# A change to a kernel

A Trainium2 kernel in raw Bass for eight cores. Each change is traced through the code before it is run; then its result is given, and at the end why.

## The inputs

From the reference program:

~~~python
kernel_name = 'mk_prb_d1_jaxref_1024_7a6278'
def setup_inputs(seed: int = 0):
    np.random.seed(seed)
    _w = jnp.asarray
    def _L0_attn_setup():
        import jax, jax.numpy as jnp
        import numpy as np
        LN_EPS = 1e-05
        key = jax.random.key(seed)
        ks = jax.random.split(key, 6)
        B, L, H, N = (4, 4096, 1024, 64)
        x = jax.random.normal(ks[0], (B, L, H), dtype=jnp.float32)
        gamma = jnp.ones((H,), dtype=jnp.float32)
        beta = jnp.zeros((H,), dtype=jnp.float32)
        LR = jax.random.normal(ks[1], (N,), dtype=jnp.float32)
        LI = jax.random.normal(ks[2], (N,), dtype=jnp.float32)
        CR = jax.random.normal(ks[3], (H, N), dtype=jnp.float32)
        CI = jax.random.normal(ks[4], (H, N), dtype=jnp.float32)
        D = jax.random.normal(ks[5], (H,), dtype=jnp.float32)
        return {'x': x, 'gamma': gamma, 'beta': beta, 'LR': LR, 'LI': LI, 'CR': CR, 'CI': CI, 'D': D}
    _L0_attn_in = _L0_attn_setup()
    def _L0_ffn_setup():
        import jax, jax.numpy as jnp
        import numpy as np
        B, S, H = (4, 2048, 1024)
        F = 4096
        E = 8
        JITTER_EPS = 0.01
        def _sparse_mixer_top2(scores, jitter_eps):
            vals, idx = jax.lax.top_k(scores, 2)
            neg_inf = -jnp.inf
            m1 = vals[:, :1]
            factor1 = jnp.maximum(jnp.abs(scores), m1)
            mask1 = (m1 - scores) / factor1 > 2 * jitter_eps
            p1 = jax.nn.softmax(jnp.where(mask1, neg_inf, scores), axis=-1)
            mult1 = jnp.take_along_axis(p1, idx[:, :1], axis=-1)[:, 0]
            m2 = vals[:, 1:2]
            factor2 = jnp.maximum(jnp.abs(scores), m2)
            mask2 = (m2 - scores) / factor2 > 2 * jitter_eps
            top1_onehot = jnp.arange(scores.shape[-1])[None, :] == idx[:, :1]
            s2 = jnp.where(top1_onehot, neg_inf, scores)
            p2 = jax.nn.softmax(jnp.where(mask2, neg_inf, s2), axis=-1)
            mult2 = jnp.take_along_axis(p2, idx[:, 1:2], axis=-1)[:, 0]
            return (mult1, mult2, idx)
        key = jax.random.key(seed)
        k0, k1, k2, k3, k4 = jax.random.split(key, 5)
        hidden_states = jax.random.normal(k0, (B, S, H), dtype=jnp.float32)
        gate_w = jax.random.normal(k1, (E, H), dtype=jnp.float32) * 0.02
        w1 = jax.random.normal(k2, (E, F, H), dtype=jnp.float32) * 0.02
        w2 = jax.random.normal(k3, (E, H, F), dtype=jnp.float32) * 0.02
        w3 = jax.random.normal(k4, (E, F, H), dtype=jnp.float32) * 0.02
        return {'hidden_states': hidden_states, 'gate_w': gate_w, 'w1': w1, 'w2': w2, 'w3': w3}
    _L0_ffn_in = _L0_ffn_setup()
    _d = {
        "L0_attn_x": _L0_attn_in["x"],
        "L0_attn_gamma": _L0_attn_in["gamma"],
        "L0_attn_beta": _L0_attn_in["beta"],
        "L0_attn_LR": _L0_attn_in["LR"],
        "L0_attn_LI": _L0_attn_in["LI"],
        "L0_attn_CR": _L0_attn_in["CR"],
        "L0_attn_CI": _L0_attn_in["CI"],
        "L0_attn_D": _L0_attn_in["D"],
        "L0_ffn_gate_w": _L0_ffn_in["gate_w"],
        "L0_ffn_w1": _L0_ffn_in["w1"],
        "L0_ffn_w2": _L0_ffn_in["w2"],
        "L0_ffn_w3": _L0_ffn_in["w3"],
    }
    _x0 = _d["L0_attn_x"]
    _d["L0_attn_x"] = jax.random.normal(jax.random.fold_in(jax.random.key(seed), 1), (1, 16384, 1024), dtype=_x0.dtype)
    del _x0
    return _d
~~~

## The kernel

This version passes the check below. Parts that the changes do not touch are left out, as marked.

~~~python
import math
import numpy as np
import concourse.bass as bass
import concourse.mybir as mybir
from concourse.bass_utils import run_bass_kernel_spmd
F32 = mybir.dt.float32
BF16 = mybir.dt.bfloat16
I32 = mybir.dt.int32
AF = mybir.ActivationFunctionType
OP = mybir.AluOpType
H = 1024
L = 16384
NCORE = 8
LC = L // NCORE
T = 128
NOWN = LC // T
NPRE = (L - LC) // T
GRP = 16
NGRP = NPRE // GRP
NPAIR = NPRE // 2
CAP = 576
# ... lines 22 to 24 left out
TILE_ROWS = (128, 128, 128, 128, 64)
NTT = len(TILE_ROWS)
FULL = 4 * T
# ... lines 28 to 34 stand in the diff
FAR_SLOT = 32
NST = 64
E = 8
F = 4096
NF = F // 128
NBLK = 24
NSLOT = 40
EPS = 1e-5
JIT2 = 0.02
TWO_PI = float(np.float32(2.0 * math.pi))
TWO_PI_ERR = float(np.float64(TWO_PI) - 2.0 * math.pi)
# ... lines 46 to 59 stand in the diff
    places = []
    for s in range(E * NSLOT):
# ... lines 62 to 90 left out
    slot = last + 1
    y_slot = []
    for i in range(2 * NOWN + 1):
        pe.setdefault(slot, []).append(("half", i))
        if i > 0:
            e = slot if slot % NSLOT >= NF else slot + 1
            act.setdefault(e, []).append(("y", i - 1))
            y_slot.append(e)
# ... lines 99 to 105 stand in the diff
            last = put("u", (j + 1, h), 0)
        slot = last if last % NSLOT >= NF else last + 1
    pool = {}
    for j in range(NOWN):
# ... lines 110 to 113 left out
        else:
            i = r // 2 + 9
            i = 13 if i < 13 else i
            where, ready = (q, i), q * NSLOT + 2 * (i - 9) + 2
            if i >= NBLK:
# ... lines 119 to 125 stand in the diff
    d_x = nc.dram_tensor("x_shift", [L, H], F32, kind="ExternalInput").ap()
    d_mask = nc.dram_tensor("mask_pre", [128, NPRE], F32, kind="ExternalInput").ap()
    d_xt = nc.dram_tensor("x_ownT", [NXT, 128, 4096], F32, kind="ExternalInput").ap()
    d_gw = nc.dram_tensor("gate_w", [128, 64], F32, kind="ExternalInput").ap()
    d_w13 = nc.dram_tensor("w13", [E, 16, 128, 4096], F32, kind="ExternalInput").ap()
    d_w2 = nc.dram_tensor("w2", [E, 8, 128, 4096], F32, kind="ExternalInput").ap()
    d_c = nc.dram_tensor("C_rows", [128, 1024], F32, kind="ExternalInput").ap()
# ... lines 133 to 136 left out
    d_out = nc.dram_tensor("out", [LC + CAP, H], F32, kind="ExternalOutput").ap()
    d_xn = nc.dram_tensor("xn_rows", [LC + CAP, H], BF16, kind="Internal").ap()
    d_list = nc.dram_tensor("expert_lists", [E * LSTR + CAP, 2], F32, kind="Internal").ap()
    DVE_STEPS, PE_STEPS, ACT_STEPS, POOL_STEPS = plan()
    A = nc.alloc_sbuf_tensor
    RINGF = A("RINGF", [128, 8 * 2048], F32)
    HTF = A("HTF", [128, 16 * CAP], F32)
    XT = A("XT", [128, 8 * CAP], BF16)
    ROWB = A("ROWB", [128, NTT * H], BF16)
    YBB = A("YBB", [128, NTT * H], F32)
# ... lines 147 to 149 left out
    ENTRY = A("ENTRY", [128, NOWN * 4], F32)
    SLOTI = A("SLOTI", [128, 2 * NOWN], I32)
    PASSI = A("PASSI", [128, 64], I32)
# ... lines 153 to 159 stand in the diff
    OWNS = A("OWNS", [128, 64], F32)
    PST = A("PST", [128, 64], F32)
# ... lines 162 to 164 left out
    WRK = A("WRK", [128, 4608], F32)
# ... lines 166 to 168 left out
    RING = [RINGF[:, i * 2048:(i + 1) * 2048].bitcast(BF16) for i in range(8)]
    HT = HTF[:, :].bitcast(BF16)
    ROWS = [ROWB[:, i * H:(i + 1) * H] for i in range(NTT)]
    YB = [YBB[:, i * H:(i + 1) * H] for i in range(NTT)]
    TT = XPX[:, :].bitcast(BF16)[:, 0:3 * H]
    CC = XPX[:, :].bitcast(BF16)[:, 3 * H:5 * H]
# ... lines 175 to 181 stand in the diff
    SB = [SSB[:, i * 512:(i + 1) * 512] for i in range(3)]
    R1, NB1, R2 = (OWNS[:, i * 16:(i + 1) * 16] for i in range(3))
    WB = WRK[:, :].bitcast(BF16)
    XP = [GB, BB, WRK[:, 0:H], WRK[:, H:2 * H]]
# ... lines 186 to 193 stand in the diff
    RP = GBB[:, :]
    KF = GBB[:, 0:H]
    PTMP = WRK[:, 0:H]
    C1F = WRK[:, H:2 * H]
    CSTG = SSB[:, 0:H]
# ... lines 199 to 201 left out
    FAF, FBF, FP, LK, ONESF = (WRK[:, 3904 + i * 128:4032 + i * 128] for i in range(5))
    GATEF = WRK[:, 4544:4608]
    ONEHOT, BEFORE, ONES = (ROUTEB[:, i * 128:(i + 1) * 128] for i in range(3))
    RSC = [RSCB[:, i * 128:(i + 1) * 128] for i in range(10)]
    SCORES, ORDER, KEEP2, NEAR2 = (SSB[:, 1024 + i * 128:1152 + i * 128] for i in range(4))
    GATEC, GSUM, ANG = X0[:, 0:64], X0[:, 64:72], X0[:, 72:200]
# ... lines 208 to 210 left out
    CONSTI, CONSTF = X0[:, 504:532].bitcast(I32), X0[:, 532:560]
# ... lines 212 to 215 left out
    CHUNKW = X0[:, 856:976].bitcast(BF16)
    PICK = X0[:, 1024:2048].bitcast(BF16)
    PS = [nc.alloc_psum_tensor(f"PSF{i}", [128, 512], F32) for i in range(8)]
    LA, LB, LQR, LQS, SGN, WCOL, NPI, PAR = (LAM[:, i:i + 1] for i in range(8))
    TMP = [LAM[:, 8 + i:9 + i] for i in range(11)]
    def pow_a(k):
        return LAM[:, 20 + k:21 + k]
# ... lines 223 to 269 left out
        scale = o3(R1).broadcast_to([128, NOWN, E])
# ... lines 271 to 365 left out
        for step in (1, 2, 4):
# ... lines 367 to 429 left out
    def own_scales(v, lo, hi):
# ... lines 431 to 440 left out
        v.tensor_mul(OT[:, 0:n], OV[:, 0:n], OY[:, 0:n])
# ... lines 442 to 455 stand in the diff
            v.tensor_mul(TMP[1], pow_s(k), pow_s(k))
            v.scalar_tensor_tensor(pow_s(k + 1), pow_a(k), 2.0, pow_s(k), OP.mult, OP.mult)
# ... lines 458 to 460 left out
    def unit_column(v, col, top):
        v.memset(col[0:64], top)
        v.memset(col[64:128], 1.0 - top)
# ... lines 464 to 484 left out
    cur = [0, 1, 2]
    def advance(v, h, k, add):
        src, dst = SB[cur[h]], SB[cur[2]]
# ... lines 488 to 491 left out
        cur[h], cur[2] = cur[2], cur[h]
        return v.drain()
    SEM_NAMES = (
# ... lines 495 to 499 left out
        "lags", "taps_mm", "taps", "wave_tr", "resp_mm", "resp_ev",
# ... lines 501 to 507 stand in the diff
        "adds_settled", "adds_done") + tuple("tail_%d" % q for q in range(E + NX)) \
        + ("extra_list",) + tuple("own_x_%d" % j for j in range(NOWN // 2)) \
# ... lines 510 to 512 left out
    sm = {n: nc.alloc_semaphore(n) for n in SEM_NAMES}
    def unit(q, f, c):
        return (q * NF + f) * 2 + c
# ... lines 516 to 518 left out
        return q * 16 + 2 * n + pair + 1
# ... lines 520 to 531 stand in the diff
        return sm["list_in" if q < E else "extra_list"]
    def lists_in(q):
        return 16 * E if q < E else 16 * (q - E + 1)
# ... lines 535 to 540 left out
    def entry(eng, reg, col):
        eng.reg_load(reg, PASSI[0:1, col:col + 1])
        return reg
    def in_order(eng, reg, body, i=0):
# ... lines 545 to 548 left out
    def load_list(eng, q, row):
        rows = d_list[row:row + NTT * T, :] if isinstance(row, int) else d_list[bass.ds(row, NTT * T), :]
        eng.dma_start(out=LISTB[:, q * 2 * NTT:(q + 1) * 2 * NTT].rearrange("p (t w) -> p t w", w=2),
                      in_=rows.rearrange("(t p) w -> p t w", p=128)).then_inc(list_sem(q), 16)
# ... lines 553 to 581 stand in the diff
        def prefix_loads(kind, first, count):
            for c in range(count):
                if c >= NXP:
                    sp.wait_ge(sm[kind + "_x"], c - NXP + 1)
                sp.dma_start(out=XP[c % NXP], in_=d_x[(first + c) * T:(first + c + 1) * T, :]).then_inc(
                    sm["%s_in_%d" % (kind, c % NXP)], 16)
            sp.wait_ge(sm[kind + "_x"], count)
        sp.wait_ge(sm["far"], 1)
# ... lines 590 to 592 left out
        sp.dma_start(out=GB, in_=d_gamma.unsqueeze(0).partition_broadcast(128)).then_inc(sm["gb_in"], 16)
        sp.dma_start(out=BB, in_=d_beta.unsqueeze(0).partition_broadcast(128)).then_inc(sm["gb_in"], 16)
        for j in range(NOWN):
            if j >= 2:
                sp.wait_ge(sm["u_rdy"], 2 * (j - 1))
            sp.dma_start(out=NR[j % 2], in_=d_xn[j * T:(j + 1) * T, :]).then_inc(sm["nr_%d" % (j % 2)], 16)
        sp.wait_ge(sm["extra_tab"], 1)
        def extra(sp, i):
            load_list(sp, E + i, sp.value_load(PASSI[0:1, 48 + i:49 + i]))
# ... lines 602 to 609 stand in the diff
        sp.wait_ge(sm["adds_settled"], E)
    def gpsimd_prog(g):
        g.dma_start(out=DROW, in_=d_D.unsqueeze(0)).then_inc(sm["d_in"], 16)
        g.dma_start(out=MASKB[:], in_=d_mask).then_inc(sm["mask_in"], 16)
# ... lines 614 to 620 stand in the diff
        g.affine_select(IDF[:], IDF[:], [[-1, 128]], OP.is_equal, 0.0, base=0,
                        channel_multiplier=1).then_inc(sm["ident_done"], 1)
        g.affine_select(IDB[:], IDB[:], [[-1, 128]], OP.is_equal, 0.0, base=0,
                        channel_multiplier=1).then_inc(sm["ident_done"], 1)
        g.affine_select(BEFORE, BEFORE, [[1, 128]], OP.is_gt, 0.0, base=0,
                        channel_multiplier=-1).then_inc(sm["order_mat"], 1)
        ids = ENTRY[:, :].bitcast(I32).rearrange("p (j k w) -> p j k w", k=2, w=2)
        for k in range(2):
            g.iota(ids[:, :, k, 0:1], [[T, NOWN], [1, 1]], base=0, channel_multiplier=1).then_inc(sm["token_ids"], 1)
        g.iota(XROW[:, 0:32], [[256, 16], [1, 2]], base=0, channel_multiplier=2)
        g.iota(XROW[:, 32:48], [[256, 8], [1, 2]], base=0, channel_multiplier=2).then_inc(sm["token_ids"], 1)
# ... lines 632 to 636 left out
        def load_block(q, i, e):
            b = q * NBLK + i
            was, wi = (b - 8) // NBLK, (b - 8) % NBLK
            if b >= 8 and wi < 16:
                g.wait_ge(sm["gu_mm"], unit(was, 2 * wi + 1, 1) + 1)
            elif b >= 8:
                g.wait_ge(sm["dn_mm"], down_pair(was, wi - 16, 1))
            if b < 8:
                g.wait_ge(sm["sc_mm"], b // 2 + 1)
            if e is not None:
                src = d_w13[e, i] if i < 16 else d_w2[e, i - 16]
                g.dma_start(out=RING[b % 8], in_=src).then_inc(ring_sem(b), 16)
                return
            table = (d_w13 if i < 16 else d_w2).rearrange("e i p (h c) -> (e i p h) c", h=2)
            for h in range(2):
                c = (q - E) * 2 * NBLK + 2 * i + h
                g.indirect_dma_start(
                    out=RING[b % 8][:, h * 2048:(h + 1) * 2048], out_offset=None, in_=table,
                    in_offset=bass.IndirectOffsetOnAxis(ap=XROW[:, c:c + 1], axis=0)).then_inc(ring_sem(b), 16)
        def gather_rows(q):
            if q == 0:
                g.wait_ge(sm["ids0"], 1)
# ... lines 659 to 664 stand in the diff
                if q > 0:
                    at = LISTB[0:n, (q * NTT + t) * 2:(q * NTT + t) * 2 + 1].bitcast(I32)
# ... lines 667 to 682 left out
        def settle_adds(q):
# ... lines 684 to 686 left out
            g.sem_inc(sm["adds_settled"], 1)
        own_added = [0]
        def add_ready(q, i):
            for j in POOL_STEPS.get((q, i), ()):
                g.wait_ge(sm["y_ev"], 2 * (j + 1))
                g.dma_start(out=d_out[j * T:(j + 1) * T, :], in_=YT[j % 2],
                            accum_op=OP.add).then_inc(sm["y_add_%d" % (j % 2)], 16)
                own_added[0] += 1
        def settle_own():
            for b in range(2):
# ... lines 697 to 709 stand in the diff
        started = 8
        for n in range(2 * NOWN):
# ... lines 712 to 719 left out
        g.wait_ge(sm["scattered"], 16 * 2 * NOWN)
# ... lines 721 to 723 left out
        for q in range(E):
            for i in range(NBLK):
                add_ready(q, i)
                if q > 0 or i >= started:
# ... lines 728 to 735 stand in the diff
                    gather_rows(q + 1)
# ... lines 737 to 750 left out
        in_order(g, nx, extra)
# ... lines 752 to 758 stand in the diff
        s.wait_ge(sm["lam_in"], 16)
# ... lines 760 to 764 left out
        s.activation(FA, FAF, AF.Identity)
        s.activation(FB, FBF, AF.Identity)
# ... lines 767 to 774 stand in the diff
        def normal(j):
            s.wait_ge(sm["own_st"], sum(1 for lo, hi in STATS if lo <= j))
            b = j % OWN_ROWS
            if j >= OWN_ROWS:
                s.wait_ge(sm["xn_st_%d" % b], 16 * (j // OWN_ROWS))
            s.activation(OWNROW[b], XOWN[j], AF.Identity, bias=NB1[:, j:j + 1],
# ... lines 781 to 786 stand in the diff
        s.wait_ge(sm["pass_tab"], 1)
        nx = s.alloc_register("extra_passes")
        far = s.alloc_register("far_groups")
        def norm(kind, n):
# ... lines 791 to 794 left out
            s.activation(NB[k], XP[n % NXP], AF.Identity, bias=PST[:, 44 + k:45 + k],
                         scale=PST[:, 40 + k:41 + k]).then_inc(sm[kind + "_x"], 1)
        def far_groups():
            for n in range(NFAR):
                norm("far", n)
# ... lines 800 to 818 left out
        def between(slot):
            for step, n in ACT_STEPS.get(slot, ()):
# ... lines 821 to 824 left out
                if step == "y":
# ... lines 826 to 828 left out
                        s.wait_ge(sm["y_add_%d" % (j % 2)], 16 * (j // 2))
# ... lines 830 to 836 stand in the diff
            n = TILE_ROWS[k]
            w = (q * NTT + k) * 2 + 1
            return s.activation(YB[k][0:n, qq * 256:(qq + 1) * 256], down_out(qq, k), AF.Identity,
                                scale=LISTB[0:n, w:w + 1])
        def experts(s, q):
            for f in range(NF):
                for c in range(2):
                    u = unit(q, f, c)
                    s.wait_ge(sm["gu_mm"], u + 1)
# ... lines 846 to 849 left out
                                 AF.Silu).then_inc(sm["silu"], 1)
# ... lines 851 to 865 stand in the diff
                            weigh(q, qq, k).then_inc(sm["dn_ev"], 1)
# ... lines 867 to 873 left out
    def tensor_prog(t):
# ... lines 875 to 920 left out
        far = t.alloc_register("far_groups")
# ... lines 922 to 933 left out
        def inverse(i, flipped):
            t.wait_ge(sm["prod"], i + 1)
# ... lines 936 to 947 stand in the diff
            u = UB[j % 2][:, h * 512:(h + 1) * 512]
            t.wait_ge(sm["u_rdy"], 2 * j + h + 1)
            if 0 < i < 2 * NOWN - 1:
                t.wait_ge(sm["st_ev"], min(i, 2 * NOWN - 2))
            t.matmul(PS[4][:, :], FA, u, start=True, stop=True, skip_group_check=True)
            mm = t.matmul(PS[5][:, :], FB, u, start=True, stop=True, skip_group_check=True)
            if j + 1 < NOWN:
                mm = t.matmul(PS[6][:, :], A1T, u, start=True, stop=True, skip_group_check=True)
            mm.then_inc(sm["fwd_mm"], 1)
        def prefix_pair(kind, p):
            for c in (2 * p, 2 * p + 1):
# ... lines 959 to 963 left out
                for h in range(2):
# ... lines 965 to 972 stand in the diff
                t.wait_ge(sm["c_in"], 16)
# ... lines 974 to 984 left out
            if step == "gm":
# ... lines 986 to 988 left out
                for i in range(GRP):
                    mm = t.matmul(PS[6][:, 256:256 + NGRP], ATAB[:, i * 128:(i + 1) * 128], masks[:, i, :],
                                  start=(i == 0), stop=(i == GRP - 1), skip_group_check=True)
                mm.then_inc(sm["gm_mm"], 1)
            if step == "taps":
                t.wait_ge(sm["lags"], 1)
                t.wait_ge(sm["cs_ev"], 2)
                t.matmul(PS[4 + n][:, :], LK, C1F[:, n * 512:(n + 1) * 512], start=True,
                         stop=True).then_inc(sm["taps_mm"], 1)
# ... lines 998 to 1006 stand in the diff
                    table_step(step, n)
                if step == "pair":
                    prefix_pair("pre", n)
                if step == "half":
                    if n > 0:
                        inverse(n - 1, flipped)
# ... lines 1013 to 1020 stand in the diff
        def gate_up_unit(q, f, c, n):
            b = q * NBLK + f // 2
            u = unit(q, f, c)
            o = CHUNK[c][0]
            for m in range(2):
                for hc in range(8):
                    w = ((f % 2) * 16 + m * 8 + hc) * 128
                    mm = t.matmul(PS[unit_bank(u) + m][:, 0:n], RING[b % 8][:, w:w + 128],
# ... lines 1029 to 1031 left out
        def gate_up(q):
            for f in range(NF):
# ... lines 1034 to 1036 left out
                for c in range(2):
# ... lines 1038 to 1055 left out
                    with t.Else():
                        with t.If_cmp(rows, MIDWIDTH, comp_op="IS_LE"):
                            gate_up_unit(q, f, c, MIDWIDTH - CHUNK[c][0]).then_inc(sm["gu_mm"], 1)
                        with t.Else():
                            gate_up_unit(q, f, c, CHUNK[c][1]).then_inc(sm["gu_mm"], 1)
                if q < E:
                    between(q * NSLOT + f, NTT * (q + 1))
        def project(q, n, k):
            b = q * NBLK + 16 + n
            rows_k = TILE_ROWS[k]
            for i in range(16):
                f = (n % 2) * 16 + i
                opens = f == 0 and k % 2 == 0
                mm = t.matmul(down_out(n // 2, k), HT[:, f * CAP + k * T:f * CAP + k * T + rows_k],
# ... lines 1070 to 1080 stand in the diff
                b = q * NBLK + 16 + n
                qq = n // 2
                t.wait_ge(ring_sem(b), ring_full(b))
                if n == 0:
                    t.wait_ge(sm["gmul"], unit(q, NF - 1, 0) + 1)
                if n == 1:
                    t.wait_ge(sm["gmul"], unit(q, NF - 1, 1) + 1)
                if n % 2 == 0 and qq >= 2:
                    t.wait_ge(sm["dn_ev"], 16 * q + 4 * (qq - 1))
                if q < E:
                    with t.If_ne(wide, 0):
                        short_tile(q, n)
                    if n % 2 == 1:
                        with t.Else():
                            t.sem_inc(sm["tail_mm"], 1)
                else:
                    short_tile(q, n)
                for pair in range(2):
                    if n == 0 and pair == 1:
                        t.wait_ge(sm["gmul"], unit(q, NF - 1, 1) + 1)
                    if n % 2 == 0 and qq >= 1 and pair == 0:
                        t.wait_ge(sm["tail_ev"], 4 * q + qq)
                    if n % 2 == 0 and qq >= 1 and pair == 1:
# ... lines 1104 to 1109 stand in the diff
                        t.wait_ge(sm["y_ev"], done)
                    flip_rows(t, q + 1, FLIPS.index(n))
# ... lines 1112 to 1132 left out
    def vector_prog(v):
# ... lines 1134 to 1210 left out
        def own_stats(lo, hi):
            for j in range(lo, hi):
                v.wait_ge(sm["own_x_%d" % (j // 2)], 32)
                v.bn_stats(BSO[:, j * 12:j * 12 + 6], XOWN[j][:, 0:512])
                v.bn_stats(BSO[:, j * 12 + 6:j * 12 + 12], XOWN[j][:, 512:1024])
            v.drain()
            for j in range(lo, hi):
                v.bn_aggr(MVO[:, 2 * j:2 * j + 2], BSO[:, j * 12:j * 12 + 12])
            v.drain()
            own_scales(v, lo, hi).then_inc(sm["own_st"], 1)
# ... lines 1221 to 1237 left out
        v.drain().then_inc(sm["flag"], 1)
        own_stats(*STATS[1])
# ... lines 1240 to 1252 stand in the diff
        first_places(v, RSC[8]).then_inc(sm["places"], 1)
        for half in range(2):
# ... lines 1255 to 1260 left out
        v.drain().then_inc(sm["far"], 1)
        near_tops(v).then_inc(sm["nears"], 1)
        far = v.alloc_register("far_groups")
# ... lines 1264 to 1307 left out
        def far_groups():
            for p in range(NFAR // 2):
                for k in range(4):
                    pair_step("far", "stat%d" % k, p)
                if p % 8 == 7:
# ... lines 1313 to 1339 stand in the diff
                if n == 0:
                    v.tensor_copy(FP[0:64, 0:1], LA[0:64])
                    v.tensor_copy(FP[64:128, 0:1], LB[64:128])
                    v.drain()
                for k in range(n, min(n + 2, 7)):
                    double(v, FP, 0, 1 << k, 1 << k, k)
            if step == "lags":
# ... lines 1347 to 1356 stand in the diff
                v.tensor_copy(PST[:, 48:48 + NGRP], PS[6][:, 256:256 + NGRP]).then_inc(sm["gm_ev"], 1)
# ... lines 1358 to 1364 left out
            if step == "kfd":
                v.wait_ge(sm["d_in"], 16)
                v.tensor_add(KF[0:1], KF[0:1], DROW)
# ... lines 1368 to 1374 stand in the diff
                if step == "group":
                    group_step("pre", 0, n, NGRP - 1)
                if step == "affine":
                    if n == 0:
                        v.wait_ge(sm["gb_in"], 32)
                    hs = slice(n * 512, (n + 1) * 512)
                    src, dst = SB[cur[n]], SB[cur[2]]
# ... lines 1382 to 1386 left out
                if step == "u":
                    j, h = n
                    hs = slice(h * 512, (h + 1) * 512)
# ... lines 1390 to 1392 left out
                    v.scalar_tensor_tensor(tmp, NR[j % 2][:, hs], R2[:, j:j + 1], GB[:, hs], OP.mult, OP.mult)
# ... lines 1394 to 1424 stand in the diff
                    o, n = CHUNK[c]
                    v.tensor_mul(HT[:, f * CAP + o:f * CAP + o + n],
                                 SILT[:, (u % 2) * 320:(u % 2) * 320 + n],
# ... lines 1428 to 1434 stand in the diff
                    take_rows(q + 1, FLIPS.index(k))
# ... lines 1436 to 1512 left out
~~~

## The check

Each version is built for the chip and then run in the instruction-level simulator with its race detector on. The run must end, and the outputs must be finite and agree with the reference within bounds. A version can fail by a data race, a semaphore race, a deadlock, NaN or inf, wrong values, a read of memory that it has not written, or a refusal by the build. The simulator fills memory that was never written with NaN and refuses most reads of bytes that still belong to an earlier tile.

## Change 1, to the kernel above

~~~diff
--- before.py
+++ after.py
@@ -28,7 +28,7 @@
 NX = 7
 NXT = 4
 OWN_ROWS = 9
-STATS = ((0, 8), (8, 14), (14, 16))
+STATS = ((0, 8), (8, 12), (12, 16))
 FLIPS = (1, 2, 3, 4, 5)
 NXP = 4
 NFAR = NPRE - GRP
@@ -46,14 +46,16 @@
 HALF_PI = 0.5 * math.pi
 PI_C = float(np.float32(math.pi))
 MAGIC = float(0x5F3759DF)
-DVE_TABLES = {2: ("c1f", 0), 3: ("c1f", 1), 4: ("cc", 0), 5: ("rp", 0), 6: ("rp", 2), 7: ("rp", 4), 8: ("rp", 6),
-              9: ("rp", 8), 10: ("rp", 9), 11: ("rp", 10), 12: ("fp", 0), 13: ("fp", 2), 14: ("fp", 4), 15: ("fp", 6),
-              16: ("lags", 0), 18: ("gm", 0), 21: ("kf", 0), 22: ("kfd", 0)}
-PE_TABLES = {1: ("cs", 0), 13: ("rpt", 0), 14: ("rpt", 1), 17: ("gm", 0), 18: ("taps", 0), 19: ("taps", 1),
-             24: ("resp", 0), 25: ("resp", 1), 26: ("resp", 2), 27: ("resp", 3)}
-ACT_TABLES = {15: ("pow", 0), 16: ("pow", 2), 26: ("resp", 0), 28: ("resp", 1)}
+DVE_TABLES = {2: ("c1f_a", 0), 3: ("c1f_b", 0), 4: ("c1f_a", 1), 5: ("c1f_b", 1), 6: ("cc_1", 0), 7: ("cc_2", 0),
+              8: ("rp_0", 0), 9: ("rp", 0), 10: ("rp", 2), 11: ("rp", 4), 12: ("rp_one", 6), 13: ("rp_one", 7),
+              14: ("rp_one", 8), 15: ("rp_lo", 9), 16: ("rp_hi", 9), 17: ("rp_lo", 10), 18: ("rp_hi", 10),
+              19: ("fp", 0), 20: ("fp", 2), 21: ("fp", 4), 22: ("fp", 6), 23: ("lags", 0), 25: ("gm", 0),
+              28: ("kf", 0), 29: ("kfd", 0)}
+PE_TABLES = {1: ("cs", 0), 19: ("rpt", 0), 20: ("rpt", 1), 24: ("gm", 0), 25: ("taps", 0), 26: ("taps", 1),
+             29: ("resp", 0), 30: ("resp", 1)}
+ACT_TABLES = {21: ("pow", 0), 22: ("pow", 2), 30: ("resp", 0), 31: ("resp", 1)}
 def room(slot):
-    if slot <= FAR_SLOT:
+    if slot < FAR_SLOT + 5:
         return 0
     return 1 if slot % NSLOT < NF else 2
 def plan():
@@ -99,7 +101,7 @@
         if i == 2 * NOWN:
             break
         j, h = i // 2, i % 2
-        for name in ("prod_a", "prod_b", "prod_s"):
+        for name in ("prod_a", "prod_b", "prod_c", "prod_s", "prod_t"):
             last = put(name, i, slot + 1)
         if j + 1 < NOWN:
             put("state", i, 0)
@@ -119,7 +121,7 @@
                 where, ready = (q + 1, i - NBLK), e
         pool.setdefault(where, []).append(j)
         assert j + 2 >= NOWN or ready + 2 <= y_slot[2 * (j + 2)], (j, ready, y_slot[2 * (j + 2)])
-    assert slot < E * NSLOT
+    assert slot < E * NSLOT and min(pool) >= (1, 7)
     return steps, pe, act, pool
 def build_program():
     nc = bass.Bass("TRN2", target_bir_lowering=False)
@@ -153,7 +155,7 @@
     XROW = A("XROW", [128, NX * 48], I32)
     LISTB = A("LISTB", [128, (E + NX) * NTT * 2], F32)
     ATAB = A("ATAB", [128, GRP * 128], BF16)
-    FT = A("FT", [128, 8 * 128], BF16)
+    FT = A("FT", [128, 6 * 128], BF16)
     XPX = A("XPX", [128, 3584], F32)
     GBB = A("GBB", [128, 2 * H], F32)
     SSB = A("SSB", [128, 3 * 512], F32)
@@ -175,7 +177,7 @@
     XOWN = [HTF[:, i * H:(i + 1) * H] for i in range(9)] + YB + [XPX[:, 2560:3584], WRK[:, 2048:3072]]
     XTG = [RINGF[:, g * 4096:(g + 1) * 4096] for g in range(NXT)]
     X0 = XT[:, :].bitcast(F32)
-    A1T, FA, FB, IA, IAN, IB, GP, GQ = (FT[:, i * 128:(i + 1) * 128] for i in range(8))
+    A1T, FA, FB, IA, IB, GS = (FT[:, i * 128:(i + 1) * 128] for i in range(6))
     T1, T2, T4 = (TT[:, i * H:(i + 1) * H] for i in range(3))
     C1, C2 = CC[:, 0:H], CC[:, H:2 * H]
     GB, BB = GBB[:, 0:H], GBB[:, H:2 * H]
@@ -186,8 +188,8 @@
     NB = [WB[:, 4096 + i * H:4096 + (i + 1) * H] for i in range(4)]
     NR = [WB[:, i * H:(i + 1) * H] for i in range(2)]
     UB = [WB[:, 2048 + i * H:2048 + (i + 1) * H] for i in range(2)]
-    PR = [WB[:, 4096 + i * 512:4096 + (i + 1) * 512] for i in range(4)]
-    PQ = [WB[:, 6144 + i * 512:6144 + (i + 1) * 512] for i in range(2)]
+    EVEN, ODD, STATE = (WB[:, 4096 + i * 512:4096 + (i + 1) * 512] for i in range(3))
+    PT = [WRK[:, 2816:3328], XPX[:, 2560:3072], XPX[:, 3072:3584]]
     YT = [ATAB[:, :].bitcast(F32), WRK[:, 3584:4608]]
     OWNROW = ROWS + [GBB[:, :].bitcast(BF16)[:, i * H:(i + 1) * H] for i in range(OWN_ROWS - NTT)]
     SCT = XPX[:, 1024:1536]
@@ -442,14 +444,17 @@
         v.drain()
         v.tensor_mul(R2[:, js], OT[:, 0:n], OY[:, 8:8 + n])
         return v.drain()
-    def double(v, tab, lo, hi, m, k):
-        src, dst = tab[:, lo:lo + m], tab[:, hi:hi + m]
-        t = PTMP[:, 0:m]
+    def double_cross(v, tab, lo, m, k):
+        src, t = tab[:, lo:lo + m], PTMP[:, 0:m]
         v.tensor_scalar(t[0:64], src[64:128], pow_s(k)[0:64], None, OP.mult)
         v.tensor_scalar(t[64:128], src[0:64], pow_s(k)[64:128], None, OP.mult)
         v.drain()
-        v.scalar_tensor_tensor(dst, src, pow_a(k), t, OP.mult, OP.add)
-        v.drain()
+    def double_sum(v, tab, lo, hi, m, k):
+        v.scalar_tensor_tensor(tab[:, hi:hi + m], tab[:, lo:lo + m], pow_a(k), PTMP[:, 0:m], OP.mult, OP.add)
+        v.drain()
+    def double(v, tab, lo, hi, m, k):
+        double_cross(v, tab, lo, m, k)
+        double_sum(v, tab, lo, hi, m, k)
     def square_powers(v):
         for k in range(11):
             v.tensor_mul(TMP[0], pow_a(k), pow_a(k))
@@ -501,7 +506,7 @@
         "flag", "flag_mm", "far", "pre_st", "pre_x", "pre_mm", "pre_grp",
         "far_st", "far_x", "far_mm", "far_grp", "gb_in",
         "nr_0", "nr_1", "u_rdy", "fwd_mm", "prod", "st_ev", "inv_mm", "y_ev", "y_add_0", "y_add_1",
-        "base_0", "base_1", "base_2", "base_3", "list_in", "row_0", "row_1", "row_2", "row_3", "row_4",
+        "base", "list_in", "row_0", "row_1", "row_2", "row_3", "row_4",
         "xt_tr", "xt_ev",
         "ring_0", "ring_1", "ring_2", "ring_3", "ring_4", "ring_5", "ring_6", "ring_7",
         "gu_mm", "silu", "gmul", "dn_mm", "dn_ev", "tail_mm", "tail_ev", "added",
@@ -520,12 +525,10 @@
     def down_bank(qq, j):
         return (3 * qq + j) % 4
     def down_out(qq, k):
-        n = TILE_ROWS[k]
-        bank = PS[down_bank(qq, 0 if k == 4 else 1 + k // 2)]
-        return bank[0:n, (k % 2) * 256:(k % 2) * 256 + 256]
-    BASE = ((14, 15, 0, 1, 2), (3, 4, 5), (6, 7, 8), (9, 10, 11, 12, 13))
-    def base_stored(eng, part):
-        eng.wait_ge(sm["base_%d" % part], 16 * len(BASE[part]))
+        bank = PS[down_bank(qq, 1 + k // 2)]
+        return bank[:, (k % 2) * 256:(k % 2) * 256 + 256]
+    def short_out(qq, odd):
+        return PS[down_bank(qq, 0)][64 * odd:64 * odd + 64, 0:256]
     def flip_bank(q, k):
         return PS[2 if q == 0 and k % 2 == 1 else 7][:, :].bitcast(BF16)
     def list_sem(q):
@@ -553,29 +556,30 @@
     def sync_prog(sp):
         sp.dma_start(out=GATEF, in_=d_gw).then_inc(sm["gate_in"], 16)
         def load_own(j):
-            sp.dma_start(out=XOWN[j], in_=d_x[(NPRE + j) * T:(NPRE + j + 1) * T, :]).then_inc(sm["own_x_%d" % (j // 2)], 16)
-        for j in range(8):
+            sp.dma_start(out=XOWN[j], in_=d_x[(NPRE + j) * T:(NPRE + j + 1) * T, :]).then_inc(
+                sm["own_x_%d" % (j // 2)], 16)
+        for j in range(12):
             load_own(j)
         for g in range(NXT):
             sp.dma_start(out=XTG[g], in_=d_xt[g]).then_inc(sm["xt_in_%d" % g], 16)
         sp.wait_ge(sm["empty_ids"], 1)
         sp.wait_ge(sm["empty_w"], 1)
         sp.dma_start(out=d_list.rearrange("(c s) w -> c (s w)", s=CAP), in_=EMPTY).then_inc(sm["empty_stored"], 16)
-        for j in range(8, NOWN):
+        for j in range(12, NOWN):
             load_own(j)
+        for j in range(NOWN):
+            b = j % OWN_ROWS
+            sp.wait_ge(sm["own_n"], j + 1)
+            sp.dma_start(out=d_xn[j * T:(j + 1) * T, :], in_=OWNROW[b]).then_inc(sm["xn_st_%d" % b], 16)
         sp.wait_ge(sm["pad_zero"], 1)
         for t in range(NTT):
             n = TILE_ROWS[t]
             sp.dma_start(out=d_xn[LC + t * T:LC + t * T + n, :],
                          in_=CC[0:n, 0:H]).then_inc(sm["pad_stored"], 16)
         for j in range(NOWN):
-            b = j % OWN_ROWS
-            sp.wait_ge(sm["own_n"], j + 1)
-            sp.dma_start(out=d_xn[j * T:(j + 1) * T, :], in_=OWNROW[b]).then_inc(sm["xn_st_%d" % b], 16)
-        for part in range(4):
-            for j in BASE[part]:
-                sp.wait_ge(sm["own_x_%d" % (j // 2)], 32)
-                sp.dma_start(out=d_out[j * T:(j + 1) * T, :], in_=XOWN[j]).then_inc(sm["base_%d" % part], 16)
+            sp.wait_ge(sm["gu_mm"], unit(0, 3 * j // 2 + 1, 1) + 1)
+            sp.dma_start(out=d_out[j * T:(j + 1) * T, :],
+                         in_=d_x[(NPRE + j) * T:(NPRE + j + 1) * T, :]).then_inc(sm["base"], 16)
         sp.wait_ge(sm["resp_mm"], 4)
         nx = sp.alloc_register("extra_passes")
         far = sp.alloc_register("far_groups")
@@ -602,8 +606,7 @@
             sp.wait_ge(list_sem(E + i), lists_in(E + i))
         in_order(sp, nx, extra)
         sp.wait_ge(sm["adds_done"], 1)
-        for part in range(4):
-            base_stored(sp, part)
+        sp.wait_ge(sm["base"], 16 * NOWN)
         for b in range(2):
             sp.wait_ge(sm["y_add_%d" % b], 16 * NOWN // 2)
         sp.wait_ge(sm["added"], 64 * E)
@@ -614,7 +617,7 @@
         g.iota(ANG[:, :].bitcast(I32), [[1, 128]], base=0, channel_multiplier=0)
         g.iota(CONSTI[:, 0:6], [[T, 6]], base=1, channel_multiplier=0)
         g.iota(CONSTI[:, 6:22], [[1, NOWN]], base=0, channel_multiplier=0)
-        g.iota(CONSTI[:, 22:27], [[T, 5]], base=LC, channel_multiplier=1)
+        g.iota(CONSTI[:, 22:27], [[T, 5]], base=0, channel_multiplier=1)
         g.iota(CONSTI[:, 27:28], [[1, 1]], base=0, channel_multiplier=1)
         g.iota(KI32[:, 0:1], [[1, 1]], base=0, channel_multiplier=1).then_inc(sm["index_done"], 1)
         g.wait_ge(sm["ident_ones"], 1)
@@ -659,6 +662,8 @@
             else:
                 g.wait_ge(list_sem(q), lists_in(q))
                 g.wait_ge(sm["xt_tr"], NTT * q)
+            if q == 1:
+                g.wait_ge(sm["pad_stored"], 16 * NTT)
             for t in range(NTT):
                 n = TILE_ROWS[t]
                 at = IDS0[0:n, t:t + 1]
@@ -697,13 +702,11 @@
                 if own_added[0] > b:
                     g.wait_ge(sm["y_add_%d" % b], 16 * ((own_added[0] - b + 1) // 2))
         g.wait_ge(sm["own_x_%d" % (NOWN // 2 - 1)], 32)
-        for i in range(3):
-            load_block(0, i, 0)
+        load_block(0, 0, 0)
         for b in range(OWN_ROWS):
             g.wait_ge(sm["xn_st_%d" % b], 16 * len(range(b, NOWN, OWN_ROWS)))
-        g.wait_ge(sm["pad_stored"], 16 * NTT)
         gather_rows(0)
-        for i in range(3, 8):
+        for i in range(1, 8):
             load_block(0, i, 0)
         g.wait_ge(sm["empty_stored"], 16)
         g.wait_ge(sm["entries"], 1)
@@ -728,8 +731,7 @@
                     load_block(q, i, q)
                 if i == 7 and q > 0:
                     if q == 1:
-                        for part in range(4):
-                            base_stored(g, part)
+                        g.wait_ge(sm["base"], 16 * NOWN)
                     settle_own()
                     add_rows(q - 1)
                 if i == (started if q == 0 else 7) and q + 1 < E:
@@ -752,7 +754,6 @@
         g.drain().then_inc(sm["adds_done"], 1)
     def scalar_prog(s):
         s.dma_start(out=LAM[:, 8:10], in_=d_lam).then_inc(sm["lam_in"], 16)
-        s.dma_start(out=CSTG, in_=d_c).then_inc(sm["c_in"], 16)
         s.wait_ge(sm["angles"], 1)
         s.activation(FAF, FP, AF.Sin, bias=NPI, scale=TWO_PI / 256.0)
         s.activation(FBF, LK, AF.Sin, bias=NPI, scale=TWO_PI / 256.0).then_inc(sm["waves"], 1)
@@ -767,8 +768,6 @@
         s.activation(IA, FAF, AF.Identity, scale=WCOL)
         s.wait_ge(sm["wave_tr"], 1)
         s.activation(IB, PS[6][:, 128:256], AF.Identity, scale=WCOL)
-        s.drain()
-        s.activation(IAN, IA, AF.Identity, scale=-1.0)
         s.wait_ge(sm["lam_ang"], 1)
         s.activation(TMP[0], TMP[5], AF.Sin)
         s.activation(TMP[1], TMP[6], AF.Sin).then_inc(sm["lam_sin"], 1)
@@ -781,6 +780,7 @@
                          scale=R1[:, j:j + 1]).then_inc(sm["own_n"], 1)
         for j in range(NOWN):
             normal(j)
+        s.dma_start(out=CSTG, in_=d_c).then_inc(sm["c_in"], 16)
         s.wait_ge(sm["nears"], 1)
         s.activation(RSC[2], RSC[2], AF.Exp)
         s.activation(NEAR2, NEAR2, AF.Exp).then_inc(sm["near_exp"], 1)
@@ -830,7 +830,6 @@
                     s.activation(YT[j % 2][:, h * 512:(h + 1) * 512], PS[7][:, :],
                                  AF.Identity).then_inc(sm["y_ev"], 1)
             if slot == FAR_SLOT:
-                base_stored(s, 0)
                 with s.If_ne(entry(s, far, 60), 0):
                     far_groups()
         def weigh(q, qq, k):
@@ -851,15 +850,11 @@
                 if q < E:
                     between(q * NSLOT + f)
             s.wait_ge(list_sem(q), lists_in(q))
-            if q == 0:
-                base_stored(s, 3)
-            else:
+            if q > 0:
                 s.wait_ge(sm["adds_settled"], q)
             for n in range(8):
                 qq = n // 2
                 if n % 2 == 1:
-                    s.wait_ge(sm["tail_mm"], 4 * q + qq + 1)
-                    weigh(q, qq, 4).then_inc(sm["tail_ev"], 1)
                     for pair in range(2):
                         s.wait_ge(sm["dn_mm"], down_pair(q, n, pair))
                         for k in (2 * pair, 2 * pair + 1):
@@ -936,12 +931,9 @@
             if i > 0:
                 t.wait_ge(sm["y_ev"], i)
             t.wait_ge(sm["xt_ev"], flipped)
-            t.matmul(PS[7][:, :], GP, PQ[0], start=True, stop=False, skip_group_check=True)
-            t.matmul(PS[7][:, :], GQ, PQ[1], start=False, stop=False, skip_group_check=True)
-            t.matmul(PS[7][:, :], IA, PR[0], start=False, stop=False, skip_group_check=True)
-            t.matmul(PS[7][:, :], IAN, PR[1], start=False, stop=False, skip_group_check=True)
-            t.matmul(PS[7][:, :], IB, PR[2], start=False, stop=False, skip_group_check=True)
-            t.matmul(PS[7][:, :], IB, PR[3], start=False, stop=True,
+            t.matmul(PS[7][:, :], GS, STATE, start=True, stop=False, skip_group_check=True)
+            t.matmul(PS[7][:, :], IA, EVEN, start=False, stop=False, skip_group_check=True)
+            t.matmul(PS[7][:, :], IB, ODD, start=False, stop=True,
                      skip_group_check=True).then_inc(sm["inv_mm"], 1)
         def forward(i):
             j, h = i // 2, i % 2
@@ -965,8 +957,8 @@
                     mm = t.matmul(PS[4 + h][:, :], a, NB[c % 4][:, h * 512:(h + 1) * 512], start=(i == 0),
                                   stop=(i == GRP - 1), skip_group_check=True)
             mm.then_inc(sm[kind + "_mm"], 1)
-        def far_groups():
-            for p in range(NFAR // 2):
+        def far_group(g):
+            for p in range(8 * g, 8 * g + 8):
                 prefix_pair("far", p)
         def table_step(step, n):
             if step == "cs":
@@ -998,9 +990,9 @@
             if step == "resp":
                 t.wait_ge(sm["taps"], 1)
                 t.wait_ge(sm["gm_ev"], 1)
-                h = n // 2
-                t.matmul(PS[4 + n][:, :], FAF if n % 2 == 0 else FBF, KF[:, h * 512:(h + 1) * 512], start=True,
-                         stop=True).then_inc(sm["resp_mm"], 1)
+                for k in range(2):
+                    t.matmul(PS[4 + 2 * n + k][:, :], FAF if k == 0 else FBF, KF[:, n * 512:(n + 1) * 512], start=True,
+                             stop=True).then_inc(sm["resp_mm"], 1)
         def between(slot, flipped):
             for step, n in PE_STEPS.get(slot, ()):
                 if step in ("cs", "rpt", "gm", "taps", "resp"):
@@ -1013,8 +1005,10 @@
                     if n < 2 * NOWN:
                         forward(n)
             if slot == FAR_SLOT:
-                with t.If_ne(entry(t, far, 60), 0):
-                    far_groups()
+                entry(t, far, 60)
+                for g in range(NGRP - 1):
+                    with t.If_ne(far, 0):
+                        far_group(g)
         inverses = []
         for slot in range(E * NSLOT):
             inverses.append(sum(1 for k in range(slot) for step, n in PE_STEPS.get(k, ()) if step == "half" and n > 0))
@@ -1070,11 +1064,19 @@
                               RING[b % 8][:, i * 256:(i + 1) * 256],
                               start=opens, stop=(f == NF - 1), skip_group_check=True)
             return mm
+        def project_short(q, n):
+            b = q * NBLK + 16 + n
+            for i in range(16):
+                f = (n % 2) * 16 + i
+                mm = t.matmul(short_out(n // 2, f % 2), HT[:, f * CAP + FULL:f * CAP + CAP],
+                              RING[b % 8][:, i * 256:(i + 1) * 256],
+                              start=(f < 2), stop=(f >= NF - 2), skip_group_check=True)
+            return mm
         def short_tile(q, n):
             if n % 2 == 0:
-                project(q, n, 4)
+                project_short(q, n)
             else:
-                project(q, n, 4).then_inc(sm["tail_mm"], 1)
+                project_short(q, n).then_inc(sm["tail_mm"], 1)
         def down_projection(q):
             flipped = NTT * (q + 1)
             for n in range(8):
@@ -1104,6 +1106,8 @@
                         t.wait_ge(sm["dn_ev"], 16 * q + 4 * (qq - 1) + 2)
                     project(q, n, 2 * pair)
                     project(q, n, 2 * pair + 1).then_inc(sm["dn_mm"], 1)
+                if q == 0 and n == FLIPS[0]:
+                    t.wait_ge(sm["resp_ev"], 2)
                 if q + 1 < E and n in FLIPS:
                     done = inverses[q * NSLOT + NF + n]
                     if done > 0:
@@ -1240,13 +1244,13 @@
         v.wait_ge(sm["sc_mm"], NXT)
         v.tensor_copy(SCT, PS[5][:, :])
         v.drain().then_inc(sm["sc_flat"], 1)
+        own_stats(*STATS[2])
         v.wait_ge(sm["empty_stored"], 16)
         v.wait_ge(sm["sc_tr"], 1)
         v.tensor_copy(SCORES.rearrange("p (g t e) -> p g t e", g=NXT, e=E),
                       PS[4][:, :].rearrange("p (t g w) -> p g t w", t=4, g=NXT)[:, :, :, 0:E])
         v.drain()
         top_two(v).then_inc(sm["tops"], 1)
-        own_stats(*STATS[2])
         v.wait_ge(sm["rank_mm"], 1)
         v.tensor_copy(RSC[8], PS[7][:, 128:256])
         v.drain()
@@ -1313,27 +1317,35 @@
                     for h in range(2):
                         group_step("far", p // 8, h, p // 8)
         def table_step(step, n):
-            if step == "c1f":
-                hs = slice(n * 512, (n + 1) * 512)
+            hs = slice(n * 512, (n + 1) * 512)
+            if step == "c1f_a":
                 v.wait_ge(sm["cs_tr"], 1)
                 v.tensor_scalar(PTMP[0:64, hs], PS[4 + n][64:128, :], LQS[0:64], None, OP.mult)
                 v.tensor_scalar(PTMP[64:128, hs], PS[4 + n][0:64, :], LQS[64:128], None, OP.mult)
                 v.drain()
+            if step == "c1f_b":
                 v.scalar_tensor_tensor(C1F[:, hs], PS[4 + n][:, :], LQR, PTMP[:, hs], OP.mult, OP.add)
                 v.drain().then_inc(sm["cs_ev"], 1)
-            if step == "cc":
+            if step == "cc_1":
                 v.wait_ge(sm["pad_stored"], 16 * NTT)
                 v.tensor_copy(C1, C1F)
+            if step == "cc_2":
                 v.tensor_copy(C2[0:64], C1F[64:128])
                 v.tensor_copy(C2[64:128], C1F[0:64])
-            if step == "rp":
-                if n == 0:
-                    unit_column(v, RP[:, 2047:2048], 1.0)
-                    v.memset(SSB[:, 0:1024], 0.0)
-                    v.drain()
-                for k in range(n, n + 2 if n < 8 else n + 1):
+            if step == "rp_0":
+                unit_column(v, RP[:, 2047:2048], 1.0)
+                v.memset(SSB[:, 0:1024], 0.0)
+                v.drain()
+            if step in ("rp", "rp_one"):
+                for k in range(n, n + 2 if step == "rp" else n + 1):
                     m = 1 << k
                     double(v, RP, 2048 - m, 2048 - 2 * m, m, k)
+            if step == "rp_lo":
+                m = 1 << n
+                double_cross(v, RP, 2048 - m, m, n)
+            if step == "rp_hi":
+                m = 1 << n
+                double_sum(v, RP, 2048 - m, 2048 - 2 * m, m, n)
                 if n == 10:
                     v.drain().then_inc(sm["powers"], 1)
             if step == "fp":
@@ -1347,10 +1359,8 @@
                 v.memset(LK[0:64, 0:1], 1.0)
                 v.memset(LK[64:128, 0:1], 0.0)
                 v.tensor_scalar(LK[:, 1:128], FP[:, 0:127], SGN, None, OP.mult)
-                v.tensor_copy(GP[0:64], FP[0:64])
-                v.tensor_scalar(GP[64:128], FP[0:64], -1.0, None, OP.mult)
-                v.tensor_scalar(GQ[0:64], FP[64:128], -1.0, None, OP.mult)
-                v.tensor_scalar(GQ[64:128], FP[64:128], -1.0, None, OP.mult)
+                v.tensor_copy(GS[0:64], FP[0:64])
+                v.tensor_scalar(GS[64:128], FP[64:128], -1.0, None, OP.mult)
                 v.drain().then_inc(sm["lags"], 1)
             if step == "gm":
                 v.wait_ge(sm["gm_mm"], 1)
@@ -1368,7 +1378,7 @@
                 v.drain().then_inc(sm["taps"], 1)
         def between(slot):
             for step, n in DVE_STEPS.get(slot, ()):
-                if step in ("c1f", "cc", "rp", "fp", "lags", "gm", "kf", "kfd"):
+                if slot < FAR_SLOT:
                     table_step(step, n)
                 if step in ("stat0", "stat1", "stat2", "stat3"):
                     pair_step("pre", step, n)
@@ -1394,31 +1404,45 @@
                     v.drain()
                     v.tensor_add(UB[j % 2][:, hs], tmp, BB[:, hs]).then_inc(sm["u_rdy"], 1)
                     v.drain()
-                if step in ("prod_a", "prod_b", "prod_s"):
+                if step in ("prod_a", "prod_b", "prod_c", "prod_s", "prod_t"):
                     h = n % 2
                     hs = slice(h * 512, (h + 1) * 512)
                     if n == 0 and step == "prod_a":
                         v.wait_ge(sm["resp_ev"], 2)
                     if step == "prod_a":
                         v.wait_ge(sm["fwd_mm"], n + 1)
-                        v.tensor_mul(PR[0], PS[4][:, :], T1[:, hs])
-                        v.tensor_mul(PR[1], PS[5][:, :], T2[:, hs])
+                        v.tensor_mul(PT[0], PS[4][:, :], T1[:, hs])
+                        v.tensor_mul(PT[1], PS[5][:, :], T2[:, hs])
                     elif step == "prod_b":
-                        v.tensor_mul(PR[2], PS[5][:, :], T4[:, hs])
-                        v.tensor_mul(PR[3], PS[4][:, :], T2[:, hs])
+                        v.tensor_sub(EVEN, PT[0], PT[1])
+                        v.tensor_mul(PT[2], PS[5][:, :], T4[:, hs])
+                    elif step == "prod_c":
+                        v.tensor_mul(PT[0], PS[4][:, :], T2[:, hs])
+                        v.drain()
+                        v.tensor_add(ODD, PT[2], PT[0])
+                    elif step == "prod_s":
+                        v.tensor_mul(PT[1], SB[cur[h]], C1[:, hs])
+                        v.tensor_mul(PT[2], SB[cur[h]], C2[:, hs])
                     else:
-                        v.tensor_mul(PQ[0], SB[cur[h]], C1[:, hs])
-                        v.tensor_mul(PQ[1], SB[cur[h]], C2[:, hs])
+                        v.tensor_sub(STATE[0:64], PT[1][0:64], PT[1][64:128])
+                        v.tensor_add(STATE[64:128], PT[2][64:128], PT[2][0:64])
                         v.drain().then_inc(sm["prod"], 1)
+                    v.drain()
                 if step == "state":
                     advance(v, n % 2, 7, PS[6][:, :]).then_inc(sm["st_ev"], 1)
             if slot == FAR_SLOT:
                 with v.If_ne(entry(v, far, 60), 0):
                     far_groups()
+        def fold_short(q, qq):
+            w = (q * NTT + 4) * 2 + 1
+            y = YB[4][0:64, qq * 256:(qq + 1) * 256]
+            scale = LISTB[0:64, w:w + 1]
+            v.wait_ge(sm["tail_mm"], 4 * q + qq + 1)
+            v.tensor_scalar(y, short_out(qq, 0), scale, None, OP.mult)
+            v.drain()
+            v.scalar_tensor_tensor(y, short_out(qq, 1), scale, y, OP.mult, OP.add).then_inc(sm["tail_ev"], 1)
         def experts(v, q):
             for f in range(NF):
-                if q == 0 and f in (0, 10, 21):
-                    base_stored(v, (0, 10, 21).index(f))
                 for c in range(2):
                     u = unit(q, f, c)
                     v.wait_ge(sm["silu"], u + 1)
@@ -1428,7 +1452,12 @@
                                  PS[unit_bank(u) + 1][:, 0:n]).then_inc(sm["gmul"], 1)
                 if q < E:
                     between(q * NSLOT + f)
+            v.wait_ge(list_sem(q), lists_in(q))
+            if q > 0:
+                v.wait_ge(sm["adds_settled"], q)
             for k in range(8):
+                if k % 2 == 1:
+                    fold_short(q, k // 2)
                 if q < E:
                     between(q * NSLOT + NF + k)
                 if q + 1 < E and k in FLIPS:
~~~

### Trace

1. Hunks in order.
- STATS splits become (8,12),(12,16).
- The DVE, PE and ACT table slots move, and `room` opens at slot 37.
- The product becomes five steps; an assert on `pool` is added.
- FT shrinks to six 128-column tables: GP/GQ become GS, and IAN is dropped.
- PR/PQ become bf16 EVEN/ODD/STATE plus fp32 PT (WRK and XPX).
- `double` is split in two.
- `base_0..3` become `base`.
- The short tile accumulates at PSUM partitions 0 and 64.
- Sync reorders own loads, `xn` stores, pad stores and base copies (now DRAM to DRAM).
- The iota base goes from LC to 0, and the `pad_stored` wait moves to q == 1.
- C load moves after `normal`.
- Tail evacuation moves from ACT to DVE (`fold_short`).
- `inverse` uses three matmuls.
- `resp` does two banks per step, and a `resp_ev` wait is added before the first flip.
- The far groups on PE get one If per group.

2. Space and overlap. EVEN, ODD and STATE are WB 4096 to 5632, which is WRK fp32 2048 to 2816. PT[0] is WRK 2816:3328, clear of YT[1] at 3584. PT[1] and PT[2] are XPX 2560:3584; TT ends at XPX 1536 and CC at 2560. No overlap. XOWN[14] (XPX 2560) and XOWN[15] (WRK 2048:3072) are consumed by `normal` before rows are stored and gathered, long before products. Closed.

3. Is the new inverse algebra right? Old state part: with F0 = FP[0:64], F1 = FP[64:128], GP gave F0·(P0top − P0bot) and GQ gave −F1·(P1top + P1bot). New STATE[0:64] = PT1top − PT1bot against GS[0:64] = F0, and STATE[64:128] = PT2bot + PT2top against GS[64:128] = −F1. Equal. EVEN = PS4·T1 − PS5·T2 replaces IA and IAN; ODD = PS5·T4 + PS4·T2 replaces the two IB terms. Equal.

4. Hazards between product steps: prod_a writes PT[0], PT[1]; each step ends in `v.drain()`, so prod_b reads settled data. prod_c drains before adding PT[2] and PT[0]. prod_s rewrites PT[1], PT[2] after the `v.drain()` that ends prod_c. The `prod` increment sits on the drain after STATE. Closed.

5. Operand legality of the last step. The lines are `v.tensor_sub(STATE[0:64], PT[1][0:64], PT[1][64:128])` and `v.tensor_add(STATE[64:128], PT[2][64:128], PT[2][0:64])`. PT[1] and PT[2] are slices of XPX, allocated in SBUF. In the first, input 0 starts at partition 0 and input 1 at 64, quadrants 0 and 2; in the second, 64 and 0. Is that allowed? The Trainium skill's VectorE page says the compiler back end compares the start partitions of the SBUF inputs of `tensor_tensor` and refuses the instruction with NCC_IBIR297 when they differ. These are two-tensor operations of that kind, and neither input is in PSUM. Nothing printed copies one half across first.

6. Comparison with other cross-half lines. `double_cross` uses `tensor_scalar` with one tensor and a pointer scalar, a form not in that page's list. `double_sum` has all operands from partition 0. `c1f_a` reads PSUM as its tensor. The `cc_2` copies have one input. The replaced PQ form had equal starts and left the half crossing to the matmul. So the new pair is the only printed tensor-tensor with differing SBUF starts. It is emitted for every n from 0 to 31, without a condition.

7. `fold_short`: the second operation reads `short_out(qq, 1)` in PSUM at 64, scale in SBUF at 0 and y in SBUF at 0. Its SBUF inputs share a start, with only one PSUM tensor. A drain separates the write and reread of y. Legal.

8. Short banks: down_bank(qq,0) = 3qq mod 4. For qq=0 it is bank 0; qq=1 reuses bank 0 for pair 0 after `tail_ev` ≥ 4q+1. `start=(f < 2)` opens partitions 0-63 with f=0 and 64-127 with f=1; these are separate quadrants, so neither clears the other's bits. f=30 and 31 close them. DVE's k=1 fold waits for `tail_mm` ≥ 4q+1, which PE raises in n=1, before its n=2 wait. No cycle.

9. `base`: sixteen DMAs, waited only at 256, so shared counting is harmless. The sync queue waits up to j=15: unit(0,23,1)+1 = 48 matmul units, which do not need its later prefix loads. `add_ready(1, 7)` precedes the base wait in the loop; could (1,7) hold an add? Near-prefix stats take 32 steps plus group and affine from slot 37, so the first y falls near slot 75 or later, and its add falls after (1,7). Closed as far as the printed placement goes.

10. The iota base: IDS0 empty slots seemingly gather real rows instead of pad rows. The computation of IDS0 is left out. Expert 0's weights and targets come from LISTB, so an empty slot would keep a zero weight. `xn_st` for all nine buffers is awaited before `gather_rows(0)`. No printed fault.

11. `resp`: n=0 fills banks 4 and 5 and n=1 fills 6 and 7. `gm_ev` guards bank 6. ACT evacuates at slots 30 and 31, and PE waits `resp_ev` ≥ 2 before its n=1 flip into bank 7. The `c_in` load moves later, but `cs` waits on it. Closed.

12. Weighing. Synchronisation, bank use and algebra all close on the printed lines. The one finding is the pair of two-SBUF-input operations starting at partitions 0 and 64. It depends on no schedule and is met at build time, before anything runs. The forecast is a refusal by the build. The remaining doubt is whether this check's build applies that operand rule.

Verdict before the run: the build refuses it (chance of passing: 23 in 100).

### Result

The version passed the check. It also gave the right result on a Trainium2 chip.

## Why change 1 passed

A near version failed with a data race:

~~~text
PsumBankConflict: PSUM bank conflict (core 0): PE WRITE(PSF7) and the earlier Activation READ(PSF7) both use PSUM bank 7, partitions 0-31, and nothing orders them: the earlier instruction is Activation instruction #109 and engine PE is only synchronized with Activation instructions through #105.
Prior Instruction I-2738 : ACT Activation out=[dt.bfloat16@XPX_set+2560:[[7168, 1], [1, 512]]] in=[dt.float32@PSF7_set:[[512, 1], [1, 512]], 0, 1, 0] func=ActivationFunctionType.Identity 
[cut]
~~~

From that version to this one:

~~~diff
--- before.py
+++ after.py
@@ -1107,4 +1107,6 @@
                     project(q, n, 2 * pair)
                     project(q, n, 2 * pair + 1).then_inc(sm["dn_mm"], 1)
+                if q == 0 and n == FLIPS[0]:
+                    t.wait_ge(sm["resp_ev"], 2)
                 if q + 1 < E and n in FLIPS:
                     done = inverses[q * NSLOT + NF + n]
~~~

The fragile place is PSUM bank 7 at the end of expert 0. `ACT_TABLES` now puts `("resp", 1)` at slot 31, so Activation evacuates those response banks in `between(31)`, after the `silu` increments for f = 31. PE's wait at n = 1, `sm["gmul"]` for unit(q, NF - 1, 1), therefore proves only that Activation passed the last `silu`, not the evacuation behind it. `flip_rows` for q + 1 = 1 runs at n = 1, and `flip_bank(1, k)` is always `PS[7]`. No inverse has run, so `done` is 0 and adds no wait.

The line that closes this is `t.wait_ge(sm["resp_ev"], 2)` under `q == 0 and n == FLIPS[0]`. Without it, the near version reported PE WRITE(PSF7) against Activation instruction #109, reading PSF7 into XPX, with PE synchronized only through #105. The deciding rule is in the message and in the Trainium skill's PSUM page: two engines on one bank and quadrant need an order.

In the kernel before the change, `("resp", 1)` stood at slot 28 on Activation. The `silu` steps of f = 29 to 31 followed it in the queue, so the `silu` to `gmul` chain covered the evacuation. The near version was not run on a chip.

The trace in hindsight. Step 5 went wrong. It took `v.tensor_sub(STATE[0:64], PT[1][0:64], PT[1][64:128])` and its neighbour as a certain refusal, on the skill page's NCC_IBIR297 rule. The build and the chip accepted them, so result and page disagree here. The step assumed that this build applies that check, a doubt raised only in step 12.

The same page's hang model was never applied. After the subtraction, the last first-input quadrant is 0. The addition's first input, `PT[2][64:128]`, starts in quadrant 2, so it is held. The addition is followed by `v.drain().then_inc(sm["prod"], 1)`. By that model neither instruction is exposed.

Step 11 named the right wait but gave no reason why `gmul` no longer sufficed after the move from slot 28 to 31. Step 9's slot 75 was an estimate; the printed `min(pool) >= (1, 7)` is the bound, and it alone would still admit an add at (1, 7), ahead of the `base` wait.

To carry over. When a PSUM evacuation moves to a later slot on its engine, recheck whether the semaphore chain that ordered the bank's next writer is still incremented after it. For a DVE operation with SBUF inputs in different quadrants, work through the held and drain conditions as well as the page's compiler rule.
